# Transformer block: batch mixing, routed low-rank mixtures, latent attention, pooled-routing mixture

A Trainium2 kernel in Tile, and a series of changes to it. Each change is traced through the code, then its result is given.

The kernel keeps 16 row tiles of x on chip, mixes the four batches through Gram matrices and a softmax, and then applies a layer-normalised linear map with a top-two routed low-rank mixture. It projects queries and a shared latent key, stores them in scratch DRAM, and runs causal attention over 128 units of head group, batch and head. Most large matmuls use float32r high and low parts in three passes; in most of them ScalarE makes the high part, and VectorE or GpSimd subtracts to get the low part. In the unit loop, generators for scores, transposes, context and output projection are advanced in turn, so that several units are in flight. Tile pools with a fixed slot count per tag, and dependencies tracked from the order of the code, order every reuse of a buffer.

## The inputs

The reference program's inputs, by name, type and shape:

~~~text
L0_attn_x: float32 [4, 512, 1024]
L0_ffn_W_base: float32 [1024, 1024]
L0_ffn_b_base: float32 [1024]
L0_ffn_W_gate: float32 [8, 1024]
L0_ffn_A: float32 [8, 16, 1024]
L0_ffn_B: float32 [8, 1024, 16]
L1_attn_wq_a: float32 [256, 1024]
L1_attn_q_a_ln_w: float32 [256]
L1_attn_wq_b: float32 [4096, 256]
L1_attn_wkv_a: float32 [128, 1024]
L1_attn_kv_a_ln_w: float32 [64]
L1_attn_wkv_b: float32 [6144, 64]
L1_attn_wo: float32 [1024, 4096]
L1_ffn_W: float32 [1024, 1024]
L1_ffn_b: float32 [1024]
L1_ffn_A: float32 [8, 16, 1024]
L1_ffn_B: float32 [8, 1024, 16]
L1_ffn_router_W: float32 [8, 1024]
L1_ffn_router_b: float32 [8]
~~~

## The kernel

This version passes the check below. Parts that the changes do not touch are left out, as marked.

~~~python
import math
from contextlib import ExitStack
import concourse.bass as bass
import concourse.tile as tile
from concourse import mybir
from concourse.masks import make_causal_mask, make_identity
from concourse._compat import with_exitstack
F32 = mybir.dt.float32
FR = mybir.dt.float32r
AF = mybir.ActivationFunctionType
ALU = mybir.AluOpType
AX = mybir.AxisListType
PSUM = bass.MemoryType.PSUM
DRAM = bass.MemoryType.DRAM
P = 128
NB, S, D = 4, 512, 1024
NT = NB * S // P
TPB = S // P
ND = D // P
E, R = 8, 16
ER = E * R
H, NOPE, ROPE, VD, KVR, QR = 32, 64, 64, 128, 64, 256
HG = 8
NG = H // HG
HQ = 4
Q_START, Q_END = 34 + 144 + 1, S - 1
LORA_SCALE = 32 / 16
MSCALE = 0.1 * 1.0 * math.log(128.0) + 1.0
SM_SCALE = (NOPE + ROPE) ** (-0.5) * MSCALE * MSCALE
NEG = -1.0e30
GW = 32
NGR = D // GW
# ... lines 33 to 35 left out
def block_kernel(ctx: ExitStack, tc: tile.TileContext, a: dict, out: bass.AP):
    nc = tc.nc
    V, A, G, T = nc.vector, nc.scalar, nc.gpsimd, nc.tensor
    const = ctx.enter_context(tc.tile_pool(name="const", bufs=1))
    small = ctx.enter_context(tc.tile_pool(name="small", bufs=3))
    dram = ctx.enter_context(tc.tile_pool(name="scratch", bufs=1, space=DRAM))
    xpool = tc.tile_pool(name="xres", bufs=1, side="right")
    xp = xpool.__enter__()
    x = xp.tile([P, NT, D], F32, name="x")
# ... lines 45 to 49 left out
    first = const.tile([P, 1], F32, name="first")
    V.memset(first, 1.0)
    A.activation(first, first, AF.Sqrt)
    ident = const.tile([P, P], F32, name="ident")
    make_identity(nc, ident)
    rank = const.tile([P, E], F32, name="rank")
    for e in range(E):
        G.memset(rank[:, e : e + 1], float(E - e))
    same_col = const.tile([P, GW], F32, name="same_col")
# ... lines 59 to 61 left out
    same_n = const.tile([P, NB], F32, name="same_n")
    V.tensor_reduce(same_n, ident.rearrange("p (n l) -> p n l", n=NB), AX.X, ALU.add)
    def f32(t):
        return t.bitcast(F32)
    def rsqrt(v, n, eps, name="y2", bufs=3):
        ve = small.tile([P, n], F32, name="ve")
        V.tensor_scalar(ve, v, float(eps), None, ALU.add)
        root = small.tile([P, n], F32, name="root")
        A.activation(root, ve, AF.Sqrt)
        y = small.tile([P, n], F32, name="y")
        V.reciprocal(y, root)
        t = small.tile([P, n], F32, name="nt")
        V.tensor_tensor(t, y, y, ALU.mult)
        V.tensor_tensor(t, t, ve, ALU.mult)
        V.tensor_scalar(t, t, -0.5, 1.5, ALU.mult, ALU.add)
        y2 = small.tile([P, n], F32, name=name, bufs=bufs)
        V.tensor_tensor(y2, y, t, ALU.mult)
        return y2
    def statistics(xs, tag="", bufs=3, junk=()):
        n = len(xs)
        mv = small.tile([P, n, 2], F32, name=f"mv{tag}", bufs=bufs)
        for k, xt in enumerate(xs):
            if k < len(junk):
                nm = small.tile([P, 1], F32, name="nm")
                A.activation(junk[k], xt, AF.Identity, scale=-1.0 / D, accum_out=nm)
                sq = small.tile([P, 1], F32, name="sq")
                A.activation(junk[k], xt, AF.Square, bias=nm, accum_out=sq)
                V.tensor_scalar(mv[:, k, 0:1], nm, -1.0, None, ALU.mult)
                V.tensor_scalar(mv[:, k, 1:2], sq, 1.0 / D, None, ALU.mult)
                continue
            st = small.tile([P, 2, 6], F32, name="st")
            for c in range(2):
                V.bn_stats(st[:, c, :], xt[:, c * 512 : (c + 1) * 512])
            V.bn_aggr(mv[:, k, :], st)
        return mv, rsqrt(mv[:, :, 1], n, 1e-5, f"rstd{tag}", bufs)
    def normalise(dst, xt, mv, rstd, k):
        return V.tensor_scalar(dst, xt, mv[:, k, 0:1], rstd[:, k : k + 1], ALU.subtract, ALU.mult)
    def split_psum(hi, lo, src):
        A.copy(hi, src)
        V.tensor_tensor(lo, src, f32(hi), ALU.subtract)
    def matmul3(ps, ah, al, bh, bl, start, stop, **kw):
        T.matmul(ps, lhsT=al, rhs=bh, start=start, stop=False, **kw)
        T.matmul(ps, lhsT=ah, rhs=bl, start=False, stop=False, **kw)
        T.matmul(ps, lhsT=ah, rhs=bh, start=False, stop=stop, **kw)
    def transposed(h, pools, ptp, sums=None):
        hp_, lp_ = pools
        hi = hp_.tile([P, ND, P], FR, name="hTh")
        lo = lp_.tile([P, ND, P], FR, name="hTl")
        for half in range(2):
            pt = ptp.tile([P, 4, P], F32, name="pt")
            for c in range(4):
                ch = half * 4 + c
                T.transpose(pt[:, c, :], h[:, ch * P : (ch + 1) * P], ident)
            part = slice(half * 4, half * 4 + 4)
            split_psum(hi[:, part, :], lo[:, part, :], pt)
            if sums is not None:
                dst, r0, r1 = sums
                V.tensor_reduce(dst[:, part, :], pt[:, :, r0:r1], AX.X, ALU.add)
        return hi, lo
    def broadcast_rows(pool, src, n, name):
        t = pool.tile([P, n], F32, name=name)
        nc.sync.dma_start(out=t, in_=src.partition_broadcast(P))
        return t
    def load_split(pool, stage, src, shape, name, eng=None):
        raw = stage.tile(shape, F32, name="stage")
        nc.sync.dma_start(out=raw, in_=src)
        hi = pool.tile(shape, FR, name=f"{name}_h")
        lo = pool.tile(shape, FR, name=f"{name}_l")
        A.copy(hi, raw)
        (eng or V).tensor_tensor(lo, raw, f32(hi), ALU.subtract)
        return hi, lo
    GA, GB = 20, 12
    NQA, NQ = GA // 4, NGR // 4
    wpools, aside = ExitStack(), ExitStack()
    with tc.tile_pool(name="a_hTB", bufs=1) as hTBp, tc.tile_pool(name="a_WB", bufs=GB // 4) as WBp, \
            tc.tile_pool(name="a_work", bufs=2) as wk:
        hTAp = aside.enter_context(tc.tile_pool(name="a_hTA", bufs=1))
        WAp = aside.enter_context(tc.tile_pool(name="a_WA", bufs=NQA))
        hTA = hTAp.tile([P, GA, S], F32, name="hTA")
        hTB = hTBp.tile([P, GB, S], F32, name="hTB")
        def hT(g):
            return hTA[:, g, :] if g < GA else hTB[:, g - GA, :]
        exps = []
        def weights(gram, eng):
            masked = wk.tile([P, 4 * NB, GW], F32, name="masked")
            V.tensor_tensor(masked, gram.rearrange("p g (n l) -> p (g n) l", n=NB),
                            same_col.unsqueeze(1).to_broadcast([P, 4 * NB, GW]), ALU.mult)
            sc = wk.tile([P, 4, NB], F32, name="sc")
            V.tensor_reduce(sc.rearrange("p g n -> p (g n)"), masked, AX.X, ALU.add)
            top = small.tile([P, 4, 1], F32, name="top")
            V.tensor_reduce(top, sc, AX.X, ALU.max)
            ex = wk.tile([P, 4, NB], F32, name="ex")
            V.tensor_tensor(ex, sc, top.to_broadcast([P, 4, NB]), ALU.subtract)
            exps.append(A.activation(ex, ex, AF.Exp, scale=1.0 / math.sqrt(S)))
            den = small.tile([P, 4, 1], F32, name="den")
            V.tensor_reduce(den, ex, AX.X, ALU.add)
            rden = small.tile([P, 4, 1], F32, name="rden")
            V.reciprocal(rden, den)
            pr = wk.tile([P, 4, NB], F32, name="pr")
            V.tensor_tensor(pr, ex, rden.to_broadcast([P, 4, NB]), ALU.mult)
            V.tensor_tensor(pr, pr, same_n.unsqueeze(1).to_broadcast([P, 4, NB]), ALU.add)
            wt = wk.tile([P, 4 * NB, GW], F32, name="wt", bufs=3)
            eng.tensor_tensor(
                wt, pr.rearrange("p g n -> p (g n)").unsqueeze(2).to_broadcast([P, 4 * NB, GW]),
                same_col.unsqueeze(1).to_broadcast([P, 4 * NB, GW]), ALU.mult)
            return wt.rearrange("p (g n) l -> p g (n l)", g=4)
        def turned(wt, ps, Wp):
            for g in range(4):
                T.transpose(ps[:, g, :], wt[:, g, :], ident)
            w = Wp.tile([P, 4, P], F32, name="w")
            A.copy(w, ps)
            return w
        xv = x.rearrange("p (n j) (g l) -> p j g n l", n=NB, l=GW)
        def mix(q, w, j, psp):
            ps = psp.tile([P, 4, P], F32, name="ps")
            for g in range(4):
                T.matmul(ps[:, g, :], lhsT=hT(4 * q + g)[:, j * P : (j + 1) * P], rhs=w[:, g, :],
                         start=True, stop=True)
            xs = xv[:, j, 4 * q : 4 * q + 4]
            V.tensor_tensor(xs, xs, ps.rearrange("p g (n l) -> p g n l", n=NB), ALU.add)
        psA, psB = ExitStack(), ExitStack()
        with tc.tile_pool(name="a_hB", bufs=1) as hBp, tc.tile_pool(name="a_hA", bufs=2) as hAp:
            gAp = psA.enter_context(tc.tile_pool(name="a_gA", bufs=1, space=PSUM))
            hB = [hBp.tile([P, GB, P], F32, name=f"hB{j}") for j in range(TPB)]
            junk = hBp.tile([P, D], F32, name="junk")
            gA = [gAp.tile([P, 4, P], F32, name=f"gA{q}") for q in range(NQA)]
            with tc.tile_pool(name="a_pt", bufs=NQ - NQA, space=PSUM, side="right") as ptp:
                for j in range(TPB):
                    hA = hAp.tile([P, GA, P], F32, name="hA")
# ... lines 191 to 197 left out
                    for q in range(NQ):
                        pt = ptp.tile([P, 4, P], F32, name="pt")
# ... lines 200 to 208 left out
            gBp = psB.enter_context(tc.tile_pool(name="a_gB", bufs=1, space=PSUM, side="right"))
            gB = [gBp.tile([P, 4, P], F32, name=f"gB{q}") for q in range(NQ - NQA)]
            for q in range(NQ - NQA):
                for g in range(4):
                    for j in range(TPB):
                        T.matmul(gB[q][:, g, :], lhsT=hB[j][:, 4 * q + g, :],
                                 rhs=hB[j][:, 4 * q + g, :], start=(j == 0 and g == 0),
                                 stop=(j == TPB - 1), skip_group_check=True)
            ws = [turned(weights(g, (G, V)[q % 2]), g, WAp) for q, g in enumerate(gA)]
        w0p = wpools.enter_context(tc.tile_pool(name="b_wA", bufs=1, side="right"))
        w0 = []
        def load_w0(pool, chunks, bufs):
            with tc.tile_pool(name="b_st", bufs=bufs, side="right") as stage:
                for ch in chunks:
                    w0.append(load_split(pool, stage, a["w0"][ch], [P, W0_COLS[-1][1]], f"w0{ch}",
                                         G))
        load_w0(w0p, range(ND // 2), 2)
        psA.close()
        with tc.tile_pool(name="a_ps", bufs=4, space=PSUM) as psp:
            ws += [turned(weights(g, (V, G)[q % 2]), g, WBp) for q, g in enumerate(gB)]
            with tc.issue_after(exps[-1].ins):
                A.activation(first, first, AF.Sqrt)
# ... lines 231 to 234 left out
            w0q = wpools.enter_context(tc.tile_pool(name="b_wB", bufs=1, side="right"))
            load_w0(w0q, range(ND // 2, ND), 3)
            jp = psB.enter_context(tc.tile_pool(name="a_junk", bufs=1))
            junk = jp.tile([P, D], F32, name="junk")
            stats0 = {}
            for j in range(TPB):
                for q in range(NQA, NQ):
                    mix(q, ws[q], j, psp)
                if j == 0:
                    stats0[0] = statistics([x[:, n * TPB, :] for n in range(NB)], junk=[junk] * 2)
        psB.close()
    def base(hts, w, cols, pop, part):
        hh, hl = hts
        po = []
        for c0, c1 in cols[part]:
            ps = pop.tile([P, 512], F32, name="po")
            for ch in range(ND):
                wh, wl = w[ch]
                matmul3(ps[:, 0 : c1 - c0], hh[:, ch, :], hl[:, ch, :], wh[:, c0:c1],
                        wl[:, c0:c1], start=(ch == 0), stop=(ch == ND - 1))
            po.append(ps)
        return po
    def weigh(po, rw, ptp, wk):
        hw = wk.tile([P, E, R], F32, name="hw")
        V.tensor_tensor(hw, po[0][:, 0:ER].rearrange("p (e r) -> p e r", e=E),
                        rw.unsqueeze(2).to_broadcast([P, E, R]), ALU.mult)
        pt = ptp.tile([P, 4, P], F32, name="pt")
        T.transpose(pt[:, 0, :], hw.rearrange("p e r -> p (e r)"), ident)
        hwh = wk.tile([P, P], FR, name="hwh")
        hwl = wk.tile([P, P], FR, name="hwl")
        split_psum(hwh, hwl, pt[:, 0, :])
        return hwh, hwl
    def finish(xt, po, hw, cols, bt):
        at = 0
        first = cols[-1][1] - D
        for s, (c0, c1) in enumerate(cols):
            skip = first if s == 0 else 0
            n = c1 - c0 - skip
            matmul3(po[s][:, skip : c1 - c0], hw[0], hw[1], bt[0][:, at : at + n],
                    bt[1][:, at : at + n], start=False, stop=True, skip_group_check=True)
            V.tensor_tensor(xt[:, at : at + n], xt[:, at : at + n], po[s][:, skip : c1 - c0],
                            ALU.add)
            at += n
    FIRST, LAST = slice(0, 2), slice(2, 3)
    order = [n * TPB + j for j in range(TPB) for n in range(NB)]
    x_d = [[dram.tile([P, 512], F32, name=f"x_d{t}_{k}") for k in range(2)] for t in range(NT)]
    rawp = ctx.enter_context(tc.tile_pool(name="raw", bufs=1))
    NA = QR + KVR + ROPE
    NEARLY = 1
    wA = []
    def split_shared(pool, ch):
        r = rawA[:, ch * NA : (ch + 1) * NA]
        h, l = (pool.tile([P, NA], FR, name=f"wA{ch}{k}") for k in "hl")
        A.copy(h, r)
        V.tensor_tensor(l, r, f32(h), ALU.subtract)
        wA.append((h, l))
    attn = ExitStack()
    cc = attn.enter_context(tc.tile_pool(name="c_const", bufs=1))
    def raw():
        return rawp.tile([P, ND * NA], F32, name="raw")
    stats1 = {}
    with tc.tile_pool(name="b_h", bufs=2) as hp, tc.tile_pool(name="b_hTh", bufs=2) as hTh, \
            tc.tile_pool(name="b_hTl", bufs=2) as hTl, tc.tile_pool(name="b_w", bufs=1) as bwp, \
            tc.tile_pool(name="b_work", bufs=2) as wk, \
            tc.tile_pool(name="b_pt", bufs=2, space=PSUM) as ptp, \
            tc.tile_pool(name="b_po", bufs=6, space=PSUM) as pop:
        with tc.tile_pool(name="b_stB", bufs=1) as stage:
            b0h, b0l = load_split(bwp, stage, a["b0T"], [P, D], "b0", G)
        bias0 = broadcast_rows(bwp, a["b0"], D, "bias0")
        def route(lg):
            def best(values):
                m = small.tile([P, 1], F32, name="best")
                V.tensor_reduce(m, values, AX.X, ALU.max)
                eq = wk.tile([P, E], F32, name="eq")
                V.scalar_tensor_tensor(out=eq, in0=values, scalar=m, in1=rank,
                                       op0=ALU.is_equal, op1=ALU.mult)
                k = small.tile([P, 1], F32, name="key")
                V.tensor_reduce(k, eq, AX.X, ALU.max)
                one = wk.tile([P, E], F32, name="one")
                V.tensor_scalar(one, eq, k, None, ALU.is_equal)
                return m, one
            m1, one1 = best(lg)
            rest = wk.tile([P, E], F32, name="rest")
            V.scalar_tensor_tensor(out=rest, in0=one1, scalar=NEG, in1=lg, op0=ALU.mult, op1=ALU.add)
            m2, one2 = best(rest)
            e2 = small.tile([P, 1], F32, name="e2")
            V.tensor_tensor(e2, m2, m1, ALU.subtract)
            A.activation(e2, e2, AF.Exp)
            w1 = small.tile([P, 1], F32, name="w1")
            V.tensor_scalar(w1, e2, 1.0, None, ALU.add)
            V.reciprocal(w1, w1)
            w2 = small.tile([P, 1], F32, name="w2")
            V.tensor_tensor(w2, e2, w1, ALU.mult)
            rw = wk.tile([P, E], F32, name="rw")
            V.tensor_scalar(rw, one1, w1, None, ALU.mult)
            V.scalar_tensor_tensor(out=rw, in0=one2, scalar=w2, in1=rw, op0=ALU.mult, op1=ALU.add)
            return rw
        def routed(po):
            lg = wk.tile([P, E], F32, name="lg")
            V.tensor_copy(lg, po[0][:, ER : ER + E])
            return route(lg)
        def turn0(s):
            t = order[s]
            h = hp.tile([P, D], F32, name="h")
            normed.append(normalise(h, x[:, t, :], *stats0[s // NB], s % NB))
            return transposed(h, (hTh, hTl), ptp)
        normed = []
        hts = {0: turn0(0), 1: turn0(1)}
        po = {0: base(hts[0], w0, W0_COLS, pop, slice(0, 3))}
        for s, t in enumerate(order):
            if s + 1 < NT:
                po[s + 1] = base(hts[s + 1], w0, W0_COLS, pop, FIRST)
            q, k = divmod(s, NB)
            hw = weigh(po[s], routed(po[s]), ptp, wk)
            if k == 1 and q + 1 < TPB:
                with tc.issue_after(normed[1].ins):
                    stats0[q + 1] = statistics([x[:, n * TPB + q + 1, :] for n in range(NB)])
            if s + 2 < NT:
                hts[s + 2] = turn0(s + 2)
            G.tensor_tensor(x[:, t, :], x[:, t, :], bias0, ALU.add)
            if s + 1 < NT:
                po[s + 1] += base(hts[s + 1], w0, W0_COLS, pop, LAST)
            finish(x[:, t, :], po.pop(s), hw, W0_COLS, (b0h, b0l))
            for k_ in range(2):
                nc.sync.dma_start(out=x_d[t][k_], in_=x[:, t, k_ * 512 : (k_ + 1) * 512])
            if k == NB - 1 and q < TPB - 1:
                stats1[q] = statistics([x[:, n * TPB + q, :] for n in range(NB)], "c", 4)
            if s == NT // 2:
                rawA = raw()
                for ch in range(ND):
                    nc.sync.dma_start(out=rawA[:, ch * NA : (ch + 1) * NA], in_=a["waT"][ch])
                for ch in range(NEARLY):
                    split_shared(cc, ch)
    wpools.close()
    q_d = [dram.tile([P, 2, 2, S], F32, name=f"q_d{b}") for b in range(NB)]
    kT_d = [dram.tile([P, 2, S], F32, name=f"kT_d{b}") for b in range(NB)]
    kF_d = [dram.tile([P, P], F32, name=f"kF_d{b}") for b in range(NB)]
    k_d = [dram.tile([P, TPB, KVR], F32, name=f"k_d{b}") for b in range(NB)]
    wqp = attn.enter_context(tc.tile_pool(name="c_wq", bufs=3))
    inp = attn.enter_context(tc.tile_pool(name="c_in", bufs=2))
    ropeT = cc.tile([P, 2, S], F32, name="ropeT")
    nc.sync.dma_start(out=ropeT[NOPE:P], in_=a["ropeT"])
    causal = cc.tile([P, S], F32, name="causal")
    G.memset(causal, 0.0)
    make_causal_mask(nc, causal[:, S - P : S], -NEG)
    def fetch_query(qd):
        hs = slice(qd * HQ, (qd + 1) * HQ)
        r = raw()
        n = HQ * ROPE
# ... lines 384 to 397 left out
    def prepare_query(fetched, psp):
        pe, wqn, wk_ = fetched
        wh = wqp.tile([P, 2, HQ, P], FR, name="wqh")
        wl = wqp.tile([P, 2, HQ, P], FR, name="wql")
        A.copy(wh[:, :, :, NOPE:P], pe)
        G.tensor_tensor(wl[:, :, :, NOPE:P], pe, f32(wh[:, :, :, NOPE:P]), ALU.subtract)
        ps = psp.tile([P, 2, HQ, KVR], F32, name="po")
        for c in range(2):
            for i in range(0, HQ, 2):
                T.matmul(ps[:, c, i : i + 2, :], lhsT=wqn[:, i // 2, c * P : (c + 1) * P],
                         rhs=wk_[:, i // 2, :], start=True, stop=True)
        split_psum(wh[:, :, :, 0:NOPE], wl[:, :, :, 0:NOPE], ps)
        return wh, wl
    def load_batch(b):
        q = inp.tile([P, 2, 2, S], FR, name="qT")
        nc.sync.dma_start(out=f32(q), in_=q_d[b])
        kT = inp.tile([P, 2, S], FR, name="kT")
        nc.sync.dma_start(out=f32(kT), in_=kT_d[b])
        kF = inp.tile([P, P], F32, name="kF")
        nc.sync.dma_start(out=kF, in_=kF_d[b])
        k = inp.tile([P, TPB, KVR], F32, name="k")
        nc.sync.dma_start(out=k, in_=k_d[b])
        return q, kT, kF, k
    with tc.tile_pool(name="c1_w", bufs=1, side="right") as wap, \
            tc.tile_pool(name="c1_hTh", bufs=2) as hTh, \
            tc.tile_pool(name="c1_hTl", bufs=2) as hTl, tc.tile_pool(name="c1_h", bufs=2) as hp, \
            tc.tile_pool(name="c1_work", bufs=2) as wk, \
            tc.tile_pool(name="c1_pt", bufs=2, space=PSUM) as ptp, \
            tc.tile_pool(name="c1_pq", bufs=3, space=PSUM) as pqp, \
            tc.tile_pool(name="c1_pn", bufs=2, space=PSUM) as pnp, \
            tc.tile_pool(name="c1_pw", bufs=1, space=PSUM) as pwp:
        for ch in range(NEARLY, ND):
            split_shared(wap, ch)
        qlnw = wap.tile([P, 2], F32, name="qlnw")
# ... lines 432 to 434 left out
        ropeN = wap.tile([P, 2, TPB, ROPE], F32, name="ropeN")
        nc.sync.dma_start(out=ropeN, in_=a["ropeN"])
        def turn1(s):
            h = hp.tile([P, D], F32, name="h")
            normalise(h, x[:, order[s], :], *stats1[s // NB], s % NB)
            return transposed(h, (hTh, hTl), ptp)
        def project(s, hts):
            hh, hl = hts
            pq = pqp.tile([P, NA], F32, name="pq")
            for ch in range(ND):
                matmul3(pq, hh[:, ch, :], hl[:, ch, :], wA[ch][0], wA[ch][1],
                        start=(ch == 0), stop=(ch == ND - 1))
            j = s // NB
            ss = small.tile([P, 2], F32, name="ss")
            junk = wk.tile([P, QR], F32, name="junk")
            A.activation(junk, pq[:, 0:QR], AF.Square, scale=QR ** -0.5, accum_out=ss[:, 0:1])
            A.activation(junk[:, 0:KVR], pq[:, QR : QR + KVR], AF.Square, scale=KVR ** -0.5,
                         accum_out=ss[:, 1:2])
            rs = rsqrt(ss, 2, 1e-6)
            qn = wk.tile([P, QR], F32, name="qn")
            kf = wk.tile([P, P], F32, name="kf")
            A.mul(qn, pq[:, 0:QR], rs[:, 0:1])
            V.scalar_tensor_tensor(out=kf[:, 0:KVR], in0=pq[:, QR : QR + KVR],
                                   scalar=rs[:, 1:2], in1=kvlnw, op0=ALU.mult, op1=ALU.mult)
            pe = QR + KVR
            half = ROPE // 2
            t1 = wk.tile([P, ROPE], F32, name="kt1")
            V.tensor_tensor(t1, pq[:, pe : pe + ROPE], ropeN[:, 0, j, :], ALU.mult)
            t2 = wk.tile([P, ROPE], F32, name="kt2")
            V.tensor_tensor(t2[:, 0:half], pq[:, pe + half : pe + ROPE],
                            ropeN[:, 1, j, 0:half], ALU.mult)
            V.tensor_tensor(t2[:, half:ROPE], pq[:, pe : pe + half],
                            ropeN[:, 1, j, half:ROPE], ALU.mult)
            V.tensor_tensor(kf[:, KVR:P], t1, t2, ALU.add)
            return qn, kf
        def keep(s, qk):
            qn, kf = qk
            b, j = order[s] // TPB, s // NB
            at = slice(j * P, (j + 1) * P)
            nc.sync.dma_start(out=k_d[b][:, j, :], in_=kf[:, 0:KVR])
            pn = pnp.tile([P, 3, P], F32, name="pn")
            for c in range(2):
                T.transpose(pn[:, c, :], qn[:, c * P : (c + 1) * P], ident)
            T.transpose(pn[:, 2, :], kf, ident)
            qT = wk.tile([P, 2, 2, P], FR, name="qT")
            for c in range(2):
                w = qlnw[:, c : c + 1]
                A.mul(qT[:, 0, c, :], pn[:, c, :], w)
                V.scalar_tensor_tensor(out=qT[:, 1, c, :], in0=pn[:, c, :], scalar=w,
                                       in1=f32(qT[:, 0, c, :]), op0=ALU.mult, op1=ALU.subtract)
            nc.sync.dma_start(out=q_d[b][:, :, :, at], in_=f32(qT))
            kT = wk.tile([P, 2, P], FR, name="kT")
            split_psum(kT[:, 0, :], kT[:, 1, :], pn[:, 2, :])
            nc.sync.dma_start(out=kT_d[b][:, :, at], in_=f32(kT))
            if j == 0:
                kF = wk.tile([P, P], F32, name="kF")
# ... lines 491 to 511 left out
    def fetch_w1(ch):
        r = raw()[:, 0 : 2 * W1N].rearrange("p (c n) -> p c n", c=2)
        for k in range(2):
            nc.sync.dma_start(out=r[:, k], in_=a["w1"][ch + k])
        return r
    def prepare_w1(r, pool):
        for k in range(2):
            h, l = (pool.tile([P, W1N], FR, name=f"w1{len(w1)}{q}") for q in "hl")
            A.copy(h, r[:, k])
            (V if k else G).tensor_tensor(l, r[:, k], f32(h), ALU.subtract)
            w1.append((h, l))
    w1p = ctx.enter_context(tc.tile_pool(name="d_wA", bufs=1, side="right"))
    with ExitStack() as c2:
        wup = c2.enter_context(tc.tile_pool(name="c2_wout", bufs=HG // 2, side="right"))
        cxp = c2.enter_context(tc.tile_pool(name="c2_cx", bufs=2, side="right"))
        xsp = c2.enter_context(tc.tile_pool(name="c2_x", bufs=3, side="right"))
        pso = c2.enter_context(tc.tile_pool(name="c2_pso", bufs=2, space=PSUM, side="right"))
        heads = c2.enter_context(ExitStack())
        qp = heads.enter_context(tc.tile_pool(name="c2_q", bufs=2))
        tp = heads.enter_context(tc.tile_pool(name="c2_t", bufs=3))
        pp = heads.enter_context(tc.tile_pool(name="c2_p", bufs=2))
        wop = heads.enter_context(tc.tile_pool(name="c2_wo", bufs=2))
        psq = heads.enter_context(tc.tile_pool(name="c2_psq", bufs=1, space=PSUM))
        pss = heads.enter_context(tc.tile_pool(name="c2_pss", bufs=2, space=PSUM))
        pst = heads.enter_context(tc.tile_pool(name="c2_pst", bufs=2, space=PSUM))
        psv = heads.enter_context(tc.tile_pool(name="c2_psv", bufs=1, space=PSUM))
        lo_, hi_, mid = slice(NOPE, NOPE + 32), slice(NOPE + 32, P), slice(NOPE, P)
        OF = {3: 0, 2: 512, 1: 896, 0: 1152}
        units = [(g, b, i) for g in range(NG) for b in range(NB) for i in range(HG)]
        NU = len(units)
        queries, probs, pTs, contexts, wouts = {}, {}, {}, {}, {}
        def query(u):
            g, b, i = units[u]
            wh, wl = wqs[2 * g + i // HQ]
            q = batches[g, b][0]
            ps = psq.tile([P, S], F32, name="psq")
            for c in range(2):
                matmul3(ps, wh[:, c, i % HQ, :], wl[:, c, i % HQ, :], q[:, 0, c, :], q[:, 1, c, :],
                        start=(c == 0), stop=(c == 1))
            queries[u] = ps
        def rotate_query(u):
            ps = queries[u]
            f = qp.tile([P, S], F32, name="qf")
            A.copy(f, ps)
            t1 = qp.tile([P, S], F32, name="t1", bufs=1)
            t2 = qp.tile([P, S], F32, name="t2", bufs=1)
            V.tensor_tensor(t2[lo_], ps[hi_], ropeT[hi_, 1, :], ALU.mult)
            V.tensor_tensor(t2[hi_], ps[lo_], ropeT[lo_, 1, :], ALU.mult)
            G.tensor_tensor(t1[mid], f[mid], ropeT[mid, 0, :], ALU.mult)
            G.tensor_tensor(f[mid], t1[mid], t2[mid], ALU.add)
            queries[u] = f
        def split_query(u):
            f = queries[u]
            h = qp.tile([P, S - P], FR, name="qh")
            l = qp.tile([P, S - P], FR, name="ql")
            V.tensor_copy(h, f[:, P:S])
            G.tensor_tensor(l, f[:, P:S], f32(h), ALU.subtract)
            queries[u] = f, h, l
        def scores(u):
            g, b, i_ = units[u]
            f, h, l = queries.pop(u)
            _, kT, kF, _ = batches[g, b]
            p = pp.tile([P, 1280], F32, name="p")
            mn = small.tile([P, TPB], F32, name="mn")
            rs = small.tile([P, TPB], F32, name="rs")
            for i in range(TPB - 1, -1, -1):
                n = (i + 1) * P
                ps = pss.tile([P, S], F32, name="pss")
                if i == 0:
                    T.matmul(ps[:, 0:n], lhsT=f[:, 0:P], rhs=kF, start=True, stop=True)
                else:
                    at = slice((i - 1) * P, i * P)
                    matmul3(ps[:, 0:n], h[:, at], l[:, at], kT[:, 0, 0:n], kT[:, 1, 0:n],
                            start=True, stop=True)
                to = p[:, OF[i] : OF[i] + n]
                V.tensor_tensor_reduce(out=to, in0=ps[:, 0:n], in1=causal[:, S - n : S], scale=1.0,
                                       scalar=-NEG, op0=ALU.add, op1=ALU.min,
                                       accum_out=mn[:, i : i + 1])
                A.activation(to, to, AF.Exp, bias=mn[:, i : i + 1], scale=-1.0,
                             accum_out=rs[:, i : i + 1])
                if i > 0:
                    yield
            ri = small.tile([P, TPB], F32, name="ri")
            V.reciprocal(ri, rs)
            for i in range(TPB - 1, -1, -1):
                n = (i + 1) * P
                to = p[:, OF[i] : OF[i] + n]
                if i in (3, 2):
                    V.tensor_scalar(to, to, ri[:, i : i + 1], None, ALU.mult)
                else:
                    G.tensor_tensor(to, to, ri[:, i : i + 1].to_broadcast([P, n]), ALU.mult)
            probs[u] = p
            yield
        AT = {0: 0, 3: S, 1: S + P, 2: S + 4 * P}
        def turn(u):
            p = probs.pop(u)
            pTs[u] = pT = tp.tile([P, 1280], F32, name="pT")
            for copy, js in ((A.copy, (0,)), (A.copy, (3, 1)), (V.tensor_copy, (2,))):
                ps = pst.tile([P, S], F32, name="pst")
                w = 0
                for j in js:
                    for i in range(j, TPB):
                        T.transpose(ps[:, w : w + P], p[:, OF[i] + j * P : OF[i] + (j + 1) * P], ident)
                        w += P
                copy(pT[:, AT[js[0]] : AT[js[0]] + w], ps[:, 0:w])
                yield
        def context(u):
            g, b, i = units[u]
            k = batches[g, b][3]
            if i == 0:
                contexts[g, b] = cxp.tile([P, HG // 2, S], F32, name="cx")
            ps = psv.tile([P, S], F32, name="psv")
            for j in range(TPB):
                w = S - j * P
                for n in range(2):
                    T.matmul(ps[n * KVR : (n + 1) * KVR, S - w : S], lhsT=k[:, j, :],
                             rhs=pTs[u + n][:, AT[j] : AT[j] + w], start=(j == 0),
                             stop=(j == TPB - 1))
                if j == 0:
                    yield
            A.copy(contexts[g, b][:, i // 2, :], ps)
            del pTs[u], pTs[u + 1]
            yield
        def project(g, b):
            cx = contexts.pop((g, b))
            for j in range(TPB):
                h = cxp.tile([P, HG // 2, P], FR, name="cxh")
                l = cxp.tile([P, HG // 2, P], FR, name="cxl")
                src = cx[:, :, j * P : (j + 1) * P]
                A.copy(h, src)
                G.tensor_tensor(l, src, f32(h), ALU.subtract)
                for half in range(2):
                    xd = x_d[b * TPB + j][half]
                    xs = xsp.tile([P, 512], F32, name="xs")
                    nc.sync.dma_start(out=xs, in_=xd)
                    cols = slice(half * 512, half * 512 + 512)
                    po = pso.tile([P, 512], F32, name="po")
                    for pr, (wh, wl) in enumerate(wouts[g]):
                        matmul3(po, h[:, pr, :], l[:, pr, :], wh[:, cols], wl[:, cols],
                                start=(pr == 0), stop=(pr == HG // 2 - 1))
                        if pr in (1, 2):
                            yield
                    V.tensor_tensor(xs, xs, po, ALU.add)
                    nc.sync.dma_start(out=xd, in_=xs)
                    yield
        def fetch_output(g, pr):
            wo = [wop.tile([VD, D], F32, name="wo") for k in range(2)]
            for k in range(2):
                nc.sync.dma_start(out=wo[k], in_=a["woT"][g * HG + 2 * pr + k])
            wv = wop.tile([VD, 2, KVR], F32, name="wv")
            nc.sync.dma_start(out=wv, in_=a["wv"][:, g * HG + 2 * pr : g * HG + 2 * pr + 2, :])
            return wo, wv
        def prepare_output(g, fetched):
            wouts[g] = []
            for pr in range(HG // 2):
                wo, wv = fetched
                wh = wup.tile([P, D], FR, name="woh")
                wl = wup.tile([P, D], FR, name="wol")
                for half in range(2):
                    cols = slice(half * 512, half * 512 + 512)
                    po = pso.tile([P, 512], F32, name="po")
                    for k in range(2):
                        T.matmul(po[k * KVR : (k + 1) * KVR, :], lhsT=wv[:, k, :],
                                 rhs=wo[k][:, cols], start=True, stop=True)
                    split_psum(wh[:, cols], wl[:, cols], po)
                    yield
                wouts[g].append((wh, wl))
                if pr + 1 < HG // 2:
                    fetched = fetch_output(g, pr + 1)
                yield
        def advance(gen, n=1):
            for _ in range(n):
                if gen is not None:
                    next(gen, None)
        for u in range(2):
            query(u)
            rotate_query(u)
        split_query(0)
        filler, per = None, 1
        cx = None
        for u in range(NU + 3):
            B, i = divmod(u - 3, HG)
            g, b = divmod(B, NB)
            if i == 0 and B > 0:
                filler, per = project(*divmod(B - 1, NB)), 1 + (b == 0)
            if i == HG // 2 and b == 0 and g < NG:
                filler, per = prepare_output(g, wo_raw), 1
            sc = scores(u) if u < NU else iter(())
            tn = turn(u - 1) if 0 < u <= NU else iter(())
            if u >= 3 and u % 2:
                cx = context(u - 3)
            advance(sc)
            advance(sc)
            advance(cx)
            advance(filler, per)
            advance(sc)
            if u + 1 < NU:
                split_query(u + 1)
            advance(sc)
            advance(tn)
            advance(tn)
            advance(filler, per)
            if u < NU:
                g, b, i = units[u]
                if (b, i) in ((1, 4), (NB - 1, HQ)) and g + 1 < NG:
                    wqs[2 * g + 2 + b // 2] = prepare_query(wq_raw, pso)
            if u + 2 < NU:
# ... lines 719 to 742 left out
        w1q = dp.enter_context(tc.tile_pool(name="d_wB", bufs=1))
        hTh = dp.enter_context(tc.tile_pool(name="d_hTh", bufs=4))
        hTl = dp.enter_context(tc.tile_pool(name="d_hTl", bufs=4))
        hp = dp.enter_context(tc.tile_pool(name="d_h", bufs=1))
        xtp = dp.enter_context(tc.tile_pool(name="d_x", bufs=2 * TPB))
        wk = dp.enter_context(tc.tile_pool(name="d_work", bufs=2))
        ptp = dp.enter_context(tc.tile_pool(name="d_pt", bufs=2, space=PSUM))
        def fetch(b):
            xs = []
            for j in range(TPB):
                xt = xtp.tile([P, D], F32, name="xt")
                for k in range(2):
                    nc.sync.dma_start(out=xt[:, k * 512 : (k + 1) * 512], in_=x_d[b * TPB + j][k])
                xs.append(xt)
            return xs, statistics(xs)
        xs, stats, hts, sums, rw, po = {}, {}, {}, {}, {}, {}
        def turn1(s):
            b, j = divmod(s, TPB)
            h = hp.tile([P, D], F32, name="h")
            normalise(h, xs[b][j], *stats[b], j)
            r0, r1 = max(Q_START - j * P, 0), min(Q_END - j * P, P)
            if r0 < r1:
                sums[j] = small.tile([P, ND, 1], F32, name=f"sum{j}")
            hts[s] = transposed(h, (hTh, hTl), ptp, (sums[j], r0, r1) if r0 < r1 else None)
# ... lines 767 to 774 left out
    w1r = dp.enter_context(tc.tile_pool(name="d_wC", bufs=1, side="right"))
    pop = dp.enter_context(tc.tile_pool(name="d_po", bufs=6, space=PSUM))
    prepare_w1(fetch_w1(6), w1r)
    rwT = w1r.tile([P, E, ND], F32, name="rwT")
    nc.sync.dma_start(out=rwT, in_=a["rwT"])
    rb = broadcast_rows(w1r, a["rb"], E, "rb")
    ones = w1r.tile([P, P], F32, name="ones")
# ... lines 782 to 785 left out
    bt1 = [w1r.tile([P, D], FR, name=f"b1{k}") for k in "hl"]
    A.copy(bt1[0], b1_raw)
    G.tensor_tensor(bt1[1], b1_raw, f32(bt1[0]), ALU.subtract)
    def mixture(sums):
        s = small.tile([P, ND, 1], F32, name="s")
# ... lines 791 to 793 left out
        part = wk.tile([P, E, ND], F32, name="part")
        V.tensor_tensor(part, rwT, s.rearrange("p c o -> p o c").to_broadcast([P, E, ND]), ALU.mult)
        each = small.tile([P, E], F32, name="each")
        V.tensor_reduce(each, part, AX.X, ALU.add)
        pr = ptp.tile([P, 4, P], F32, name="pt")
        T.matmul(pr[:, 0, 0:E], lhsT=ones, rhs=each, start=True, stop=True)
        lg = small.tile([P, E], F32, name="lg1")
        V.tensor_tensor(lg, pr[:, 0, 0:E], rb, ALU.add)
        nmx = small.tile([P, 1], F32, name="nmx1")
        V.tensor_reduce(nmx, lg, AX.X, ALU.max, negate=True)
        ex = small.tile([P, E], F32, name="ex1")
        den = small.tile([P, 1], F32, name="den1")
        A.activation(ex, lg, AF.Exp, bias=nmx, accum_out=den)
        rden = small.tile([P, 1], F32, name="rden1")
        V.reciprocal(rden, den)
        rw = wk.tile([P, E], F32, name="rw1")
# ... lines 810 to 834 left out
    def corr_dim(r):
        return dim * math.log(orig_max / (r * 2 * math.pi)) / (2 * math.log(base))
# ... lines 837 to 882 left out
def kernel(**inputs):
    import numpy as _np
    import concourse.bacc as _bacc
    import concourse.tile as _tile
    from concourse.bass_utils import run_bass_kernel_spmd as _run
    nc = _bacc.Bacc("TRN2", target_bir_lowering=False, num_devices=1)
    arrays, args = {}, {}
    for name, v in _laid_out({k: _np.asarray(v) for k, v in inputs.items()}).items():
        v = _np.ascontiguousarray(v)
        arrays[f"in_{name}_dram"] = v
        args[name] = nc.dram_tensor(f"in_{name}_dram", v.shape, mybir.dt.from_np(v.dtype), kind="ExternalInput").ap()
    out = nc.dram_tensor("out_0_dram", (NB * S, D), F32, kind="ExternalOutput").ap()
    with _tile.TileContext(nc) as tc:
        block_kernel(tc, args, out)
    r = _run(nc, [arrays], core_ids=[0])
    return r.results[0]["out_0_dram"].reshape(NB, S, D)
~~~

## The check

Each version is built for the chip and then run in the instruction-level simulator with its race detector on. The run must end, and the outputs must be finite and agree with the reference within bounds. A version can fail by a data race (a PSUM bank conflict among them), a semaphore race, a deadlock, NaN or inf, wrong values, a read of memory that it has not written, or a refusal by the build. The simulator fills memory that was never written with NaN and refuses most reads of bytes that still belong to an earlier tile. Tile gives a tile its slot at its first write; tiles of one tag take their slots in the order in which the code first writes them, while other ready work may be reordered; a deadlock over slots is found when the kernel is built.

## Change 1, to the kernel above

~~~diff
--- before.py
+++ after.py
@@ -528,7 +528,7 @@
         pso = c2.enter_context(tc.tile_pool(name="c2_pso", bufs=2, space=PSUM, side="right"))
         heads = c2.enter_context(ExitStack())
         qp = heads.enter_context(tc.tile_pool(name="c2_q", bufs=2))
-        tp = heads.enter_context(tc.tile_pool(name="c2_t", bufs=3))
+        tp = heads.enter_context(tc.tile_pool(name="c2_t", bufs=1))
         pp = heads.enter_context(tc.tile_pool(name="c2_p", bufs=2))
         wop = heads.enter_context(tc.tile_pool(name="c2_wo", bufs=2))
         psq = heads.enter_context(tc.tile_pool(name="c2_psq", bufs=1, space=PSUM))
@@ -536,6 +536,12 @@
         pst = heads.enter_context(tc.tile_pool(name="c2_pst", bufs=2, space=PSUM))
         psv = heads.enter_context(tc.tile_pool(name="c2_psv", bufs=1, space=PSUM))
         lo_, hi_, mid = slice(NOPE, NOPE + 32), slice(NOPE + 32, P), slice(NOPE, P)
+        AT = {0: 0, 3: S + P, 1: S + 2 * P, 2: S + 5 * P}
+        TW = S + 7 * P
+        pTh = tp.tile([P, TW], FR, name="pTh")
+        pTl = tp.tile([P, TW], FR, name="pTl")
+        V.memset(f32(pTh[:, S : S + P]), 0.0)
+        V.memset(f32(pTl[:, S : S + P]), 0.0)
         OF = {3: 0, 2: 512, 1: 896, 0: 1152}
         units = [(g, b, i) for g in range(NG) for b in range(NB) for i in range(HG)]
         NU = len(units)
~~~

The change cuts the c2_t pool from three slots per tag to one, and adds an AT layout, TW, and two tiles, pTh and pTl, each with one zeroed block, above the unchanged turn and context. Two things are to be checked: whether pTs[u] and pTs[u + 1], which context reads together, can both hold a slot, and whether turn and context index pT through the same AT.

`turn` takes every `pT` from one tag of `c2_t`, which now has one slot. `turn(0)` belongs to iteration 1, `turn(1)` to iteration 2, and `context(0)` is created at `u` = 3. For each `j` it reads `pTs[u + n]` with `n` = 0, then 1, so unit 0's last reader is `j` = 3, `n` = 0. Its `ps` is 512 F32 columns, 2 KiB, one bank, and accesses to one bank of a tile keep code order.

The circle follows. Unit 1's first `copy` into `pT` needs the slot that unit 0 holds. That slot is freed after unit 0's matmuls at `j` = 1, 2 and 3. These stand behind the `j` = 0, `n` = 1 matmul in the same bank. That matmul reads unit 1's `pT`, which has no slot. Two tiles must live in one slot.

The later line `AT = {0: 0, 3: S, 1: S + P, 2: S + 4 * P}` rebinds the new one before any call, so both functions share it, and `turn` fills all 1280 columns of `pT`. `pTh` and `pTl` have their own tags. The layout is consistent; the slots deadlock.

Verdict: it deadlocks.

Result: the version deadlocked.

~~~text
DeadlockException: Deadlock detected!
Tile kF_6217 (needed by I-6218, InstDMACopy from kernel.py::417) is waiting for a slot of tag 'kF' (without tag= or offset=, a tile's tag is its name) of pool 'c_in' (bufs=2); all of that tag's slots are held by kF_5126, kF_5558.
Tile raw_7516 (needed by I-7517, InstMemset from kernel.py::389) is waiting for a slot of tag 'raw' (without tag= or offset=, a tile's tag is its name) of pool 'raw' (bufs=1); all of that tag's slots are held by raw_6031.
Tile qT_6213 (needed by I-6214, InstDMACopy from kernel.py::413) is waiting for a slot of tag 'qT' (without tag= or offset=, a tile's tag is its name) of pool 'c_in' (bufs=2); all of that tag's slots are held by qT_5122, qT_5554.
[cut]
~~~

## Change 2, to the kernel above

~~~diff
--- before.py
+++ after.py
@@ -233,7 +233,7 @@
                     mix(q, ws[q], j, psp)
             aside.close()
             w0q = wpools.enter_context(tc.tile_pool(name="b_wB", bufs=1, side="right"))
-            load_w0(w0q, range(ND // 2, ND), 3)
+            load_w0(w0q, range(ND // 2, ND), 2)
             jp = psB.enter_context(tc.tile_pool(name="a_junk", bufs=1))
             junk = jp.tile([P, D], F32, name="junk")
             stats0 = {}
@@ -293,8 +293,8 @@
     def raw():
         return rawp.tile([P, ND * NA], F32, name="raw")
     stats1 = {}
-    with tc.tile_pool(name="b_h", bufs=2) as hp, tc.tile_pool(name="b_hTh", bufs=2) as hTh, \
-            tc.tile_pool(name="b_hTl", bufs=2) as hTl, tc.tile_pool(name="b_w", bufs=1) as bwp, \
+    with tc.tile_pool(name="b_w", bufs=1) as bwp, tc.tile_pool(name="b_hTh", bufs=2) as hTh, \
+            tc.tile_pool(name="b_hTl", bufs=2) as hTl, tc.tile_pool(name="b_h", bufs=2) as hp, \
             tc.tile_pool(name="b_work", bufs=2) as wk, \
             tc.tile_pool(name="b_pt", bufs=2, space=PSUM) as ptp, \
             tc.tile_pool(name="b_po", bufs=6, space=PSUM) as pop:
~~~

The change gives the second load_w0 call two staging slots instead of three and swaps the places of the b_w and b_h pools in the opening order. Two things are to be checked: whether each stage slot is refilled only after both readers in load_split are done with it, and whether tiles of the moved pools are first written only after the earlier tenants of those bytes are finished.

`load_split` fills `raw` with one DMA and reads it twice: `A.copy(hi, raw)` and `(eng or V).tensor_tensor(lo, raw, f32(hi), ALU.subtract)`, here on GpSimd. The second call loads four chunks, 4 to 7, so chunks 6 and 7 reuse the slots of chunks 4 and 5. A slot is free once all accessors of its tile have ended, which holds the refilling DMA behind both readers. The readers need only `hi` and `lo`, whose eight names are eight tags with a slot each. No reader waits for a later chunk, so two slots drain.

`b_w` holds `b0` high, `b0` low and `bias0`, 12 KiB per partition; `b_h` holds two slots of 4 KiB. The swap keeps the sum and moves the two pools between them by 4 KiB. The earlier left-side tenants are the `a_` pools, whose last accesses, in `mix` and `statistics`, precede `psB.close()` in the code. A first write onto their bytes waits for those accessors. They use `hT`, `ws`, `x`, `junk`, `a_ps` and `small` tiles and no tile of these `b_` pools, so the wait runs one way.

Verdict: it passes the check.

Result: the version passed the check.

## Change 3, to the kernel above

~~~diff
--- before.py
+++ after.py
@@ -369,7 +369,7 @@
     q_d = [dram.tile([P, 2, 2, S], F32, name=f"q_d{b}") for b in range(NB)]
     kT_d = [dram.tile([P, 2, S], F32, name=f"kT_d{b}") for b in range(NB)]
     kF_d = [dram.tile([P, P], F32, name=f"kF_d{b}") for b in range(NB)]
-    k_d = [dram.tile([P, TPB, KVR], F32, name=f"k_d{b}") for b in range(NB)]
+    k_d = [dram.tile([P, TPB, 3 * KVR], F32, name=f"k_d{b}") for b in range(NB)]
     wqp = attn.enter_context(tc.tile_pool(name="c_wq", bufs=3))
     inp = attn.enter_context(tc.tile_pool(name="c_in", bufs=2))
     ropeT = cc.tile([P, 2, S], F32, name="ropeT")
@@ -415,8 +415,8 @@
         nc.sync.dma_start(out=f32(kT), in_=kT_d[b])
         kF = inp.tile([P, P], F32, name="kF")
         nc.sync.dma_start(out=kF, in_=kF_d[b])
-        k = inp.tile([P, TPB, KVR], F32, name="k")
-        nc.sync.dma_start(out=k, in_=k_d[b])
+        k = inp.tile([P, TPB, 3 * KVR], FR, name="k")
+        nc.sync.dma_start(out=f32(k), in_=k_d[b])
         return q, kT, kF, k
     with tc.tile_pool(name="c1_w", bufs=1, side="right") as wap, \
             tc.tile_pool(name="c1_hTh", bufs=2) as hTh, \
@@ -471,7 +471,11 @@
             qn, kf = qk
             b, j = order[s] // TPB, s // NB
             at = slice(j * P, (j + 1) * P)
-            nc.sync.dma_start(out=k_d[b][:, j, :], in_=kf[:, 0:KVR])
+            kc = wk.tile([P, 3 * KVR], FR, name="kc")
+            A.copy(kc[:, 0:KVR], kf[:, 0:KVR])
+            A.copy(kc[:, 2 * KVR :], kf[:, 0:KVR])
+            V.tensor_tensor(kc[:, KVR : 2 * KVR], kf[:, 0:KVR], f32(kc[:, 0:KVR]), ALU.subtract)
+            nc.sync.dma_start(out=k_d[b][:, j, :], in_=f32(kc))
             pn = pnp.tile([P, 3, P], F32, name="pn")
             for c in range(2):
                 T.transpose(pn[:, c, :], qn[:, c * P : (c + 1) * P], ident)
@@ -528,7 +532,7 @@
         pso = c2.enter_context(tc.tile_pool(name="c2_pso", bufs=2, space=PSUM, side="right"))
         heads = c2.enter_context(ExitStack())
         qp = heads.enter_context(tc.tile_pool(name="c2_q", bufs=2))
-        tp = heads.enter_context(tc.tile_pool(name="c2_t", bufs=3))
+        tp = heads.enter_context(tc.tile_pool(name="c2_t", bufs=1))
         pp = heads.enter_context(tc.tile_pool(name="c2_p", bufs=2))
         wop = heads.enter_context(tc.tile_pool(name="c2_wo", bufs=2))
         psq = heads.enter_context(tc.tile_pool(name="c2_psq", bufs=1, space=PSUM))
@@ -536,6 +540,12 @@
         pst = heads.enter_context(tc.tile_pool(name="c2_pst", bufs=2, space=PSUM))
         psv = heads.enter_context(tc.tile_pool(name="c2_psv", bufs=1, space=PSUM))
         lo_, hi_, mid = slice(NOPE, NOPE + 32), slice(NOPE + 32, P), slice(NOPE, P)
+        AT = {0: 0, 3: S + P, 1: S + 2 * P, 2: S + 5 * P}
+        TW = S + 7 * P
+        pTh = tp.tile([P, TW], FR, name="pTh")
+        pTl = tp.tile([P, TW], FR, name="pTl")
+        V.memset(f32(pTh[:, S : S + P]), 0.0)
+        V.memset(f32(pTl[:, S : S + P]), 0.0)
         OF = {3: 0, 2: 512, 1: 896, 0: 1152}
         units = [(g, b, i) for g in range(NG) for b in range(NB) for i in range(HG)]
         NU = len(units)
@@ -596,42 +606,43 @@
             for i in range(TPB - 1, -1, -1):
                 n = (i + 1) * P
                 to = p[:, OF[i] : OF[i] + n]
-                if i in (3, 2):
+                if i == 3:
                     V.tensor_scalar(to, to, ri[:, i : i + 1], None, ALU.mult)
+                elif i == 2:
+                    A.mul(to, to, ri[:, i : i + 1])
                 else:
                     G.tensor_tensor(to, to, ri[:, i : i + 1].to_broadcast([P, n]), ALU.mult)
             probs[u] = p
             yield
-        AT = {0: 0, 3: S, 1: S + P, 2: S + 4 * P}
         def turn(u):
             p = probs.pop(u)
-            pTs[u] = pT = tp.tile([P, 1280], F32, name="pT")
-            for copy, js in ((A.copy, (0,)), (A.copy, (3, 1)), (V.tensor_copy, (2,))):
+            for at, js in ((0, (0,)), (S + P, (3, 1)), (S + 5 * P, (2,))):
                 ps = pst.tile([P, S], F32, name="pst")
                 w = 0
                 for j in js:
                     for i in range(j, TPB):
                         T.transpose(ps[:, w : w + P], p[:, OF[i] + j * P : OF[i] + (j + 1) * P], ident)
                         w += P
-                copy(pT[:, AT[js[0]] : AT[js[0]] + w], ps[:, 0:w])
+                split_psum(pTh[:, at : at + w], pTl[:, at : at + w], ps[:, 0:w])
                 yield
         def context(u):
             g, b, i = units[u]
             k = batches[g, b][3]
             if i == 0:
                 contexts[g, b] = cxp.tile([P, HG // 2, S], F32, name="cx")
+            dst = contexts[g, b][:, i // 2, :]
             ps = psv.tile([P, S], F32, name="psv")
-            for j in range(TPB):
+            odd = i % 2
+            for n, (j, pT) in enumerate((j, pT) for j in range(TPB) for pT in (pTl, pTh)):
                 w = S - j * P
-                for n in range(2):
-                    T.matmul(ps[n * KVR : (n + 1) * KVR, S - w : S], lhsT=k[:, j, :],
-                             rhs=pTs[u + n][:, AT[j] : AT[j] + w], start=(j == 0),
-                             stop=(j == TPB - 1))
-                if j == 0:
-                    yield
-            A.copy(contexts[g, b][:, i // 2, :], ps)
-            del pTs[u], pTs[u + 1]
-            yield
+                at, w = (S, 2 * P) if j == TPB - 1 else (AT[j], w)
+                T.matmul(ps[:, S - w : S], lhsT=k[:, j, odd * KVR : odd * KVR + P],
+                         rhs=pT[:, at : at + w], start=(n == 0), stop=(n == 2 * TPB - 1))
+            own = slice(odd * KVR, (odd + 1) * KVR)
+            other = slice((1 - odd) * KVR, (2 - odd) * KVR)
+            low = tp.tile([P, S], F32, name="low")
+            A.copy(low[own], ps[other])
+            V.tensor_tensor(dst[own], ps[own], low[own], ALU.add)
         def project(g, b):
             cx = contexts.pop((g, b))
             for j in range(TPB):
@@ -688,9 +699,8 @@
             rotate_query(u)
         split_query(0)
         filler, per = None, 1
-        cx = None
-        for u in range(NU + 3):
-            B, i = divmod(u - 3, HG)
+        for u in range(NU + 2):
+            B, i = divmod(u - 2, HG)
             g, b = divmod(B, NB)
             if i == 0 and B > 0:
                 filler, per = project(*divmod(B - 1, NB)), 1 + (b == 0)
@@ -698,11 +708,10 @@
                 filler, per = prepare_output(g, wo_raw), 1
             sc = scores(u) if u < NU else iter(())
             tn = turn(u - 1) if 0 < u <= NU else iter(())
-            if u >= 3 and u % 2:
-                cx = context(u - 3)
             advance(sc)
             advance(sc)
-            advance(cx)
+            if 0 <= u - 2 < NU:
+                context(u - 2)
             advance(filler, per)
             advance(sc)
             if u + 1 < NU:
~~~

The change computes context one head at a time from float32r high and low parts, with k stored as three blocks and pTh and pTl allocated once. Two things are to be checked: whether turn(u - 1) overwrites pTh and pTl only after context(u - 2) has read them, and whether the k slice, the zeroed block and own/other add up to exactly that head's product.

In iteration `u`, `context(u - 2)` stands before both printed `advance(tn)`, and `tn` is `turn(u - 1)`. The third advance, which the third block of `turn` needs, can only be among the lines left out, further down the loop body. The generator of `turn(u - 2)` has been replaced by then, so it writes nothing more. `pTh` and `pTl` are single tiles, and conflicting accesses to the same bytes keep code order: eight matmuls read unit `u - 2`, then `split_psum` writes unit `u - 1`. `NU + 2` trips reach all 128 units.

`kc` holds high, low, high in blocks of 64. An even head takes columns 0–127, so `ps` has the high product on partitions 0–63 and the low one on 64–127; an odd head takes 64–191 and has them swapped. Both accumulate `pTl` and `pTh`, and `dst[own]` adds `ps[own]` to the copy of `ps[other]`, which is the full product in that head's half.

`turn` writes columns 0–511 and 640–1407, so 512–639 stay zero. `j` = 3 reads 512–767 and adds zero to output columns 256–383. Only `n == 0` starts, over all 512 columns; by the Trainium skill's PSUM page, later matmuls then add.

Verdict: it passes the check.

Result: the version passed the check.

## Change 4, on top of change 3

~~~diff
--- before.py
+++ after.py
@@ -549,7 +549,7 @@
         OF = {3: 0, 2: 512, 1: 896, 0: 1152}
         units = [(g, b, i) for g in range(NG) for b in range(NB) for i in range(HG)]
         NU = len(units)
-        queries, probs, pTs, contexts, wouts = {}, {}, {}, {}, {}
+        queries, probs, contexts, wouts = {}, {}, {}, {}
         def query(u):
             g, b, i = units[u]
             wh, wl = wqs[2 * g + i // HQ]
@@ -699,8 +699,9 @@
             rotate_query(u)
         split_query(0)
         filler, per = None, 1
-        for u in range(NU + 2):
-            B, i = divmod(u - 2, HG)
+        cx = None
+        for u in range(NU + 3):
+            B, i = divmod(u - 3, HG)
             g, b = divmod(B, NB)
             if i == 0 and B > 0:
                 filler, per = project(*divmod(B - 1, NB)), 1 + (b == 0)
@@ -708,10 +709,11 @@
                 filler, per = prepare_output(g, wo_raw), 1
             sc = scores(u) if u < NU else iter(())
             tn = turn(u - 1) if 0 < u <= NU else iter(())
+            if u >= 3 and u % 2:
+                cx = context(u - 3)
             advance(sc)
             advance(sc)
-            if 0 <= u - 2 < NU:
-                context(u - 2)
+            advance(cx)
             advance(filler, per)
             advance(sc)
             if u + 1 < NU:
~~~

The change removes the pTs dictionary, lengthens the unit loop to NU + 3, and calls context(u - 3) on odd u from three onward, passing its result to advance. Two things are to be checked: whether pTh and pTl still hold unit u - 3 when context(u - 3) reads them, and whether both halves of every cx slice are written before project reads it.

`tn` is `turn(u - 1)`, so `turn(u - 2)` ran in iteration `u - 1`. Iteration `u` reaches `context(u - 3)` ahead of its own `advance(tn)`, and there is one `pTh` and one `pTl`. At `u` = 3, `context(0)` therefore multiplies unit 1's probabilities. That is a fault, but it gives finite wrong numbers, which only the comparison after the run can show.

`context` has no `yield`: it serves one unit and returns `None`, so `advance(cx)` does nothing. `if u >= 3 and u % 2:` selects units 0, 2, up to 126, which is 64 of 128. For each, `odd` is 0 and `own` is partitions 0–63, so `dst[own]` never covers partitions 64–127 of any `cx`.

At `u` = 11, `B` = 1 and `i` = 0 make `project(0, 0)` the filler. Its first `A.copy(h, src)` reads all 128 partitions of `cx`. Half of those bytes have had no write since the tile took its slot and still belong to earlier tenants. The read is refused there, before any output is compared; a chip would use stale numbers.

Verdict: it reads memory that it has not written, or goes out of bounds.

Result: the version read memory that it had not written, or went out of bounds.

~~~text
RuntimeError: Attempt to read data for sbuf tensor cx_5630 (id: 924) accessed memory that's potentially conflicting with
  - wA5h_3827 (line 287, id: 575)
  - wA5l_3828 (line 287, id: 576)
  - wA6h_3831 (line 287, id: 577)
  - wA6l_3832 (line 287, 
~~~
